# A change to a kernel

A Trainium2 kernel in raw Bass. Each change is traced through the code before it is run; then its result is given, and at the end why.

## The inputs

From the reference program:

~~~python
kernel_name = 'mk_seq_postln_d1_jaxref_r4_17ef04'
~~~

The reference program's inputs, by name, type and shape:

~~~text
L0_attn_x: float32 [32, 512, 256]
L0_attn_Wk: float32 [256, 256]
L0_attn_Wv: float32 [256, 256]
L0_attn_Wr: float32 [256, 256]
L0_attn_Wo: float32 [256, 256]
L0_attn_spatial_decay: float32 [256]
L0_attn_spatial_first: float32 [256]
L0_attn_mix_k: float32 [256]
L0_attn_mix_v: float32 [256]
L0_attn_mix_r: float32 [256]
L0_ffn_attention_mask: float32 [4, 1, 1024, 1024]
L0_ffn_position_ids: int32 [4, 1024]
L0_ffn_router_w: float32 [256, 1]
L0_ffn_router_b: float32 [1]
L0_ffn_wq: float32 [256, 256]
L0_ffn_wk: float32 [256, 256]
L0_ffn_wv: float32 [256, 256]
L0_ffn_wo: float32 [256, 256]
L0_ffn_w1: float32 [256, 1024]
L0_ffn_w2: float32 [1024, 256]
L0_ffn_ln1: float32 [256]
L0_ffn_ln2: float32 [256]
~~~

## The kernel

This version passes the check below. Parts that the changes do not touch are left out, as marked.

~~~python
import concourse.bass as bass
from concourse import mybir
from contextlib import ExitStack
import numpy as np
def rwkv_then_selected_block_kernel(nc, x_chan, w_attn, columns, mask_rows, positions,
                                    router_w, router_b, w_qk, w_v, w_o, w_up, w_down,
                                    out):
    fp32 = mybir.dt.float32
    i32 = mybir.dt.int32
    u32 = mybir.dt.uint32
    ALU = mybir.AluOpType
    ACT = mybir.ActivationFunctionType
    AX = mybir.AxisListType
    P = 128
    B, C, T = x_chan.shape
    CC = C // P
    TJ = T // P
    HALF = C // 4
    EPS = 1e-5
    RING = 4
    DEN_EXP = 32
    LN2 = 0.6931471805599453
    K = T // 8
    KC = K - 1
    NP = B // 2
    H, HD = 16, 16
    F = w_up.shape[1]
# ... lines 28 to 33 stand in the diff
    MB = positions.shape[1] // TJ
    TWO_PI_INV = 0.15915494309189535
    C1, C2, C3 = 6.28125, 0.0019340515136718750, 1.2556659146474e-06
    PI = 3.1415925
    HALF_PI = 1.5707963267948966
    MAGIC = 12582912.0
    NEG = -3.0e38
    ctx = ExitStack()
    with ctx:
        def sb(name, shape, dt=fp32):
            return ctx.enter_context(nc.sbuf_tensor(name, shape, dt))
        def sem(name):
            return ctx.enter_context(nc.semaphore(name))
        wa = sb("wa", [P, 4, CC, C])
        wqk = sb("wqk", [P, CC, 2 * C])
        wv = sb("wv", [P, CC, C])
        wo = sb("wo", [P, CC, C])
        ident = sb("ident", [P, P])
        cols = sb("cols", [P, 4 * CC + 3])
        uw = cols[:, 0:2 * CC].rearrange("p (a c) -> p a c", c=CC)
        gains = cols[:, 2 * CC:4 * CC].rearrange("p (a c) -> p a c", c=CC)
        mix = cols[:, 4 * CC:4 * CC + 3]
        euw = sb("euw", [P, 2, CC])
        ewb = sb("ewb", [P, CC, T])
        rwb = sb("rwb", [P, C])
        rwst = sb("rwst", [P, 8])
        rbb = sb("rbb", [P, 1])
        mhalf = sb("mhalf", [P, 2 * TJ])
        zero_col = sb("zero_col", [P, 1])
        lnbias = sb("lnbias", [P, 2])
        MEAN, VAR, DOT, VE, VN, S1, S2 = range(7)
        stats_all = sb("stats_all", [P, B, TJ, 7])
        weights = sb("weights", [P, TJ, B])
        meansq = sb("meansq", [P, B, TJ])
        tokval = sb("tokval", [P, B, TJ, 4])
        ptok = sb("ptok", [P, MB * TJ], i32)
        kept = sb("kept", [P, 4, C])
        ARENA = 27520
        arena = sb("arena", [P, ARENA])
        top = [0]
        def place(*shape):
            n = 1
            for s in shape:
                n *= s
            a = arena[:, top[0]:top[0] + n]
            top[0] += n
            assert top[0] <= ARENA, top[0]
            if len(shape) == 2:
                a = a.rearrange("p (a b) -> p a b", b=shape[1])
            elif len(shape) == 3:
                a = a.rearrange("p (a b c) -> p a b c", b=shape[1], c=shape[2])
            return a
        def both(*shape):
            return [place(*shape), place(*shape)]
        xt = [place(TJ, C) for _ in range(RING)]
        st6 = both(TJ, 6)
# ... lines 90 to 112 left out
        ps = ctx.enter_context(nc.psum_tensor("ps", [P, 8, 512], fp32))
# ... lines 114 to 176 left out
        mrt = place(TJ, P)
# ... lines 178 to 254 left out
        rope_part = sem("rope_part")
# ... lines 256 to 277 left out
        mt_turned = sem("mt_turned")
        mt_copied = sem("mt_copied")
        mask_picked = sem("mask_picked")
        mall_done = sem("mall_done")
# ... lines 282 to 288 left out
        rope_done = sem("rope_done")
        vblk_done = sem("vblk_done")
        qk_turned = sem("qk_turned")
        qT_done = sem("qT_done")
        kblk_done = sem("kblk_done")
# ... lines 294 to 318 left out
        hn2_turned = sem("hn2_turned")
        h2T_done = sem("h2T_done")
# ... lines 321 to 365 left out
        def pair(n):
            return At(n // RING, n % RING)
# ... lines 368 to 380 left out
            def had(self, d):
                return not isinstance(self.n, int) or self.n >= d
# ... lines 383 to 386 left out
        def _(sp):
# ... lines 388 to 421 left out
            sp.wait_ge(mt_turned, 3)
# ... lines 423 to 426 left out
        def _(pool):
# ... lines 428 to 484 left out
            def gather_mask(q):
                if q >= 6:
                    pool.wait_ge(mt_turned, q - 2)
# ... lines 488 to 497 left out
            def rope_end(q):
                pool.wait_ge(rope_part, q + 1)
# ... lines 500 to 503 left out
                last.then_inc(rope_done, 1)
            def normed2(q):
                pool.wait_ge(rstd2_done, q + 1)
                if q >= 2:
                    pool.wait_ge(hn2_turned, q - 1)
# ... lines 509 to 614 left out
        def _(pe):
            mm = nc.tensor.matmul
            def keep_warm(bank, count):
                for _ in range(count):
                    mm(ps[:, bank, 0:P], ident[:, :], ident[:, :], start=True, stop=True)
# ... lines 620 to 668 left out
                pe.wait_ge(slots_ready, group + 1)
                for j in range(TJ):
                    nc.tensor.transpose(ps[:, bank, col + j * ns:col + (j + 1) * ns], wseq[0][0:ns, j * P:(j + 1) * P], ident[0:ns, 0:ns])
                for h in range(2):
                    last = mm(ps[h * K:(h + 1) * K, bank, col + TJ * ns:col + TJ * ns + ns // 2], thr_rows[0:ns, :], ident[0:ns, h:ns:2], start=True, stop=True)
                last.then_inc(slots_turned, 1)
            def picks(first, past, bank, col):
                pe.wait_ge(oh_made, past)
                for n in range(first, past):
                    at_v = col + (PICK + 32 * tables_of(first)) * (n - first)
                    for j in range(TJ):
                        last = mm(ps[:, bank, at_v:at_v + 16], oh[:, n, j, :], tok_halves[:, 2 * n:2 * n + 2, j, :], start=(j == 0), stop=(j == TJ - 1))
                    for h in range(tables_of(first)):
                        at_t, table = at_v + 16 + 32 * h, min(2 * n + h, MB - 1)
                        for j in range(TJ):
                            last = mm(ps[:, bank, at_t:at_t + 32], oh[:, n, j, :], trig_halves[:, table * TJ + j, :], start=(j == 0), stop=(j == TJ - 1))
                last.then_inc(values_picked, 1)
            def selection(n):
                if n == 19 or 27 <= n <= 30:
                    pe.wait_ge(clamp_done, n + 1)
                if n == 19:
                    weights_turn(0)
                if n == 27:
                    slots_turn(0, 5, 0)
                if 28 <= n <= 29:
                    picks(3 * (n - 28), 3 * (n - 28) + 3, 4, 0)
                if n == 30:
                    weights_turn(1)
            def selection_read(n):
                if n >= 20:
                    pe.wait_ge(w_copied, 1)
                if n >= 28:
                    pe.wait_ge(slots_copied, 1)
                if n >= 29:
                    pe.wait_ge(values_kept, min(n - 28, 2))
                if n >= 31:
                    pe.wait_ge(w_copied, 2)
            pe.wait_ge(ident_made, 2)
            keep_warm(7, 18)
            pe.wait_ge(w_in, 16)
            periods(pe, period)
            last_periods(period, past=B)
            def mask_turn(at):
                pe.wait_ge(mrow_in[at.n % 3], 16 * (at.n // 3 + 1))
                if at.n < 2:
                    pe.wait_ge(num_done, B)
                if at.had(1):
                    pe.wait_ge(mt_copied, at.n)
                if at.had(3):
                    pe.wait_ge(sub_done, at.n - 2)
                for j in range(TJ):
                    last = nc.tensor.transpose(ps[:, 2 + j // 2, 256 + j % 2 * P:256 + (j % 2 + 1) * P],
                                               mrow(at.n)[:, j * P:(j + 1) * P], ident[:, :])
                last.then_inc(mt_turned, 1)
            def mask_pick(at):
                pe.wait_ge(mt_copied, at.n + 1)
# ... lines 725 to 731 stand in the diff
            def project_qk(at):
# ... lines 733 to 739 stand in the diff
                    last = mm(ps[:, qk_bank(at.n), :], hnT[at.par][:, c, :], wqk[:, c, :], start=(c == 0), stop=(c == CC - 1))
                last.then_inc(qk_ready, 1)
            def project_v(at):
                if at.had(3):
                    pe.wait_ge(o_done, at.n - 2)
                for c in range(CC):
                    last = mm(ps[:, 4, 0:C], hnT[at.par][:, c, :], wv[:, c, :], start=(c == 0), stop=(c == CC - 1))
                last.then_inc(v_projected, 1)
            def p_turn(at):
                pe.wait_ge(exp_done, at.n + 1)
                for t in range(4):
                    for c in range(CC):
                        last = nc.tensor.transpose(ps[:, t // 2, (t % 2 * CC + c) * P:(t % 2 * CC + c + 1) * P],
                                                   pr[at.par].rearrange("p h k -> p (h k)")[:, (t * CC + c) * P:(t * CC + c + 1) * P], ident[:, :])
                last.then_inc(p_turned, 1)
            def o_turn(at):
                pe.wait_ge(o_done, at.n + 1)
                selection_b_read(at.n + 3)
                if at.had(1):
                    pe.wait_ge(x1_done, at.n)
                for c in range(CC):
                    last = nc.tensor.transpose(ps[:, 6, c * P:(c + 1) * P], osb[at.par][:, c * P:(c + 1) * P], ident[:, :])
                last.then_inc(o_turned, 1)
            def hn_turn(at):
                pe.wait_ge(hn_made, at.n + 1)
                if at.had(1):
                    pe.wait_ge(hnT_done, at.n)
                if at.had(2):
                    pe.wait_ge(qT_done, at.n - 1)
                    pe.wait_ge(kblk_done, at.n - 1)
                for c in range(CC):
                    last = nc.tensor.transpose(ps[:, 5, c * P:(c + 1) * P], hn[at.par][:, c * P:(c + 1) * P], ident[:, :])
                last.then_inc(hn_turned, 1)
            def scores(at):
                pe.wait_ge(qT_done, at.n + 1)
                pe.wait_ge(kblk_done, at.n + 1)
                if at.had(1):
                    pe.wait_ge(pT_done, at.n)
                pe.wait_ge(mt_copied, min(at.n + 3, NP))
                for b in range(2):
                    for c in range(CC):
                        for t in range(4):
                            rows = slice(32 * t, 32 * t + 32)
                            keys = kblk[at.par][rows, c, :].rearrange("p (h k) -> p h k", h=2)
                            last = mm(ps[b * K:(b + 1) * K, t, c * P:(c + 1) * P].rearrange("p (h k) -> p h k", h=2),
                                      qT[at.par][rows, c, b * K:(b + 1) * K], keys[:, :, b * K:(b + 1) * K], start=True, stop=True)
                last.then_inc(scores_ready, 1)
            def qk_turn(at, hn_before):
                pe.wait_ge(rope_done, at.n + 1)
                pe.wait_ge(hnT_done, hn_before)
                for c in range(4):
                    last = nc.tensor.transpose(ps[:, 5, c * P:(c + 1) * P], rq[at.par][:, c * P:(c + 1) * P], ident[:, :])
                last.then_inc(qk_turned, 1)
            def values(at, v_before):
                pe.wait_ge(pT_done, at.n + 1)
                pe.wait_ge(vblk_done, v_before)
                for b in range(2):
                    for hp in range(H // 2):
                        last = mm(ps[b * K:(b + 1) * K, 4, hp * 34:(hp + 1) * 34], pT[at.par][:, hp % 4 * CC + hp // 4, b * K:(b + 1) * K],
                                  vblk[at.k][:, b, hp * 34:(hp + 1) * 34], start=True, stop=True)
                last.then_inc(pv_ready, 1)
            def project_o(at):
                pe.wait_ge(oT_done, at.n + 1)
                selection_b(at.n + 3)
                for c in range(CC):
                    last = mm(ps[:, 6, 0:C], oT[at.par][:, c, :], wo[:, c, :], start=(c == 0), stop=(c == CC - 1))
# ... lines 806 to 812 stand in the diff
            def selection_b(n):
                if n == 2:
                    picks(6, 8, 6, 256)
                if n == 3:
                    slots_turn(1, 6, 256)
                    weights_turn(2)
                if n == 4:
                    picks(8, 11, 6, 256)
                if n == 6:
                    picks(11, 14, 6, 256)
                if n == 10:
                    slots_turn(2, 6, 256)
                if n == 11:
                    picks(14, NP, 6, 256)
            def selection_b_read(n):
                if n == 3:
                    pe.wait_ge(values_kept, 3)
                if n == 4:
                    pe.wait_ge(slots_copied, 2)
                    pe.wait_ge(w_copied, 3)
                if n == 5:
                    pe.wait_ge(values_kept, 4)
                if n == 7:
                    pe.wait_ge(values_kept, 5)
                if n == 11:
                    pe.wait_ge(slots_copied, 3)
                if n == 12:
                    pe.wait_ge(values_kept, 6)
# ... lines 841 to 882 stand in the diff
            hn_turn(pair(0))
            mask_turn(pair(0))
            project_qk(pair(0))
            project_v(pair(0))
            hn_turn(pair(1))
            mask_pick(pair(0))
            outputs(At(0, B - 1))
            qk_turn(pair(0), 2)
            mask_turn(pair(1))
            mask_pick(pair(1))
            def up(g, first=0, past=FC // 2):
                pe.wait_ge(h2_split, g.n + 1)
                for k in range(first, past):
                    if g.had(1):
                        pe.wait_ge(gelu_done, FC // 2 * (g.n - 1) + k + 1)
                    for h in range(2):
                        chunk = slice((2 * k + h) * P, (2 * k + h + 1) * P)
                        for c in range(CC):
                            for t, (w, x) in enumerate(((wup_hi, h2_hi), (wup_hi, h2_lo), (wup_lo, h2_hi))):
                                last = mm(ps[:, k, h * GP * P:(h + 1) * GP * P], w[:, c, chunk], x[g.par][:, c, :],
                                          start=(c == 0 and t == 0), stop=(c == CC - 1 and t == 2))
                    last.then_inc(up_ready, 1)
            def down(g):
                pe.wait_ge(u_split, g.n + 1)
                u_hi, u_lo = u_of(g)
                if g.had(2):
                    pe.wait_ge(x2_read, GP * (g.n - 1))
                for i in range(GP):
                    for f in range(FC):
                        for t, (x, w) in enumerate(((u_hi, wdn_hi), (u_hi, wdn_lo), (u_lo, wdn_hi))):
                            last = mm(ps[:, 4 + 2 * g.par + i, 0:C], x[:, f, i * P:(i + 1) * P], w[:, f, :],
                                      start=(f == 0 and t == 0), stop=(f == FC - 1 and t == 2))
                    last.then_inc(down_ready, 1)
            def mlp_period(g):
# ... lines 917 to 924 stand in the diff
        def _(act):
            a = nc.scalar
            act.wait_ge(ang_ready, 1)
            a.activation(trt, trn, ACT.Sin).then_inc(sin_done, 1)
            a.preload_act_table_set("natural_log_exp_and_others")
            act.wait_ge(small_in, 3 * 16)
            a.activation(euw[:, :, :], uw, ACT.Exp, scale=1.0 / T).then_inc(eu_made, 1)
            act.wait_ge(consts_made, 4)
            act.wait_ge(w_in, 16)
            a.activation(w1_hi, wa[:, 0:3, 1, :], ACT.Copy).then_inc(w1_rounded, 1)
            def exp_k_of(s):
                act.wait_ge(k_ready, s.n + 1)
                if s.had(1):
                    act.wait_ge(ekv_done, s.n)
                a.activation(ek[:, :, :], psK[:, :, :], ACT.Exp).then_inc(ek_done, 1)
                a.activation(psK[:, :, :], psK[:, :, :], ACT.Exp).then_inc(ekp_done, 1)
            def exp_r_of(s):
                act.wait_ge(r_ready, s.n + 1)
                a.activation(psR[:, :, :], psR[:, :, :], ACT.Exp, scale=-1.0).then_inc(er_done, 1)
            def ln_den_of(s):
                act.wait_ge(den_done, s.n + 1)
                if s.had(2):
                    act.wait_ge(g_ready, s.n - 1)
                a.activation(ld[s.par][:, :, :], den[s.par][:, :, :], ACT.Ln, scale=2.0 ** -DEN_EXP).then_inc(ld_done, 1)
            def ln_gate_of(s):
                act.wait_ge(clamp_done, s.n + 1)
                a.activation(er[s.par][:, :, :], er[s.par][:, :, :], ACT.Ln, bias=1.0).then_inc(ls_done, 1)
            def reciprocal_of(s):
                act.wait_ge(sum_done, s.n + 1)
                a.activation(ld[s.par][:, :, :], ld[s.par][:, :, :], ACT.Exp, scale=-1.0, bias=lnbias[:, 0:1]).then_inc(rec_done, 1)
            def differences_scaled(s):
                act.wait_ge(diff_made, s.n + 1)
                if s.had(2):
                    act.wait_ge(r_ready, s.n - 1)
                for m in range(3):
                    a.activation(xm[s.par][:, m, :], diff[:, :], ACT.Copy, scale=mix[:, m:m + 1])
                a.activation(x1_hi[s.par], xc[s.k][:, 1, :], ACT.Copy).then_inc(scaled, 1)
            def evacuation_of(s):
                act.wait_ge(y_ready, s.n + 1)
                if s.had(RING):
                    act.wait_ge(row_out[s.k], 16 * s.i)
                a.activation(xt[s.k][:, :, :], psY[:, :, :], ACT.Copy).then_inc(y_read, 1)
            def variances_of(s):
                act.wait_ge(aggr_done, s.n + 1)
                a.activation(stat[s.par][:, :, VE], stat[s.par][:, :, VAR], ACT.Copy, bias=EPS)
                a.activation(stat[s.par][:, :, VN], stat[s.par][:, :, VAR], ACT.Copy, scale=1.0 + EPS / 4, bias=EPS * EPS / 4)
                a.activation(stat[s.par][:, :, MEAN], stat[s.par][:, :, MEAN], ACT.Copy, scale=-1.0).then_inc(t2_done, 1)
            def logs_of(s):
                act.wait_ge(t2_done, s.n + 1)
                if s.had(2):
                    act.wait_ge(rows_done, s.n - 1)
                a.activation(stat[s.par][:, :, S1:S2 + 1], stat[s.par][:, :, VE:VN + 1], ACT.Ln).then_inc(logs_done, 1)
            def roots_of(s):
                act.wait_ge(logs_done, s.n + 1)
                a.activation(stat[s.par][:, :, S1:S2 + 1], stat[s.par][:, :, S1:S2 + 1], ACT.Exp, scale=-0.5).then_inc(s2_done, 1)
            def rows_of(s):
# ... lines 981 to 991 left out
            def hnT_copy(at):
                act.wait_ge(hn_turned, at.n + 1)
                if at.had(2):
                    act.wait_ge(v_projected, at.n - 1)
                for c in range(CC):
                    last = a.activation(hnT[at.par][:, c, :], ps[:, 5, c * P:(c + 1) * P], ACT.Copy, scale=gains[:, 0, c:c + 1])
                last.then_inc(hnT_done, 1)
            def period(at):
# ... lines 1000 to 1017 left out
                if isinstance(at.n, int) and at.n == B - 1:
                    hnT_copy(pair(0))
# ... lines 1020 to 1025 left out
            def v_copy(at):
# ... lines 1027 to 1029 left out
                for b in range(2):
                    for h in range(2):
                        dst = vblk[at.k][h * K:(h + 1) * K, b, :].rearrange("p (n d) -> p n d", d=34)[:, :, h * HD:(h + 1) * HD]
                        src = ps[b * K:(b + 1) * K, 4, 0:C].rearrange("p (n d) -> p n d", d=2 * HD)[:, :, h * HD:(h + 1) * HD]
                        last = a.activation(dst, src, ACT.Copy)
                last.then_inc(vblk_done, 1)
            def exp_p(at):
                act.wait_ge(sub_done, at.n + 1)
                if at.n == 0:
                    act.wait_ge(zeros_made, 2 * RING + 2)
                if at.had(2):
                    act.wait_ge(p_turned, at.n - 1)
                a.activation(pr[at.par][:, :, 0:KC], sc[:, :, 0:KC], ACT.Exp).then_inc(exp_done, 1)
            def q_copy(at):
                act.wait_ge(qk_turned, at.n + 1)
                if at.had(2):
                    act.wait_ge(scores_ready, at.n - 1)
                a.activation(qT[at.par].rearrange("p c k -> p (c k)"), ps[:, 5, 0:CC * P], ACT.Copy).then_inc(qT_done, 1)
            def k_copy(at):
                for h in range(2):
                    last = a.activation(kblk[at.par][:, :, h * P:(h + 1) * P], ps[:, 5, CC * P:2 * CC * P].rearrange("p (c k) -> p c k", c=CC),
                                        ACT.Copy, scale=bm[:, h:h + 1])
                last.then_inc(kblk_done, 1)
            def pT_copy(at):
                act.wait_ge(p_turned, at.n + 1)
                if at.had(2):
                    act.wait_ge(pv_ready, at.n - 1)
                a.activation(pT[at.par].rearrange("p n k -> p (n k)"), ps[:, 0:2, :].rearrange("p b k -> p (b k)"), ACT.Copy).then_inc(pT_done, 1)
            def oT_copy(at):
                act.wait_ge(o_turned, at.n + 1)
                a.activation(oT[at.par].rearrange("p c k -> p (c k)"), ps[:, 6, 0:C], ACT.Copy).then_inc(oT_done, 1)
            def norm2_of(at):
                act.wait_ge(x1_done, at.n + 1)
                a.activation(squares, x1[:, at.n, :], ACT.Square, accum_out=norm2[at.par][:, 0:1]).then_inc(ssq2_done, 1)
                act.wait_ge(ssq2_done, at.n + 1)
                a.activation(norm2[at.par][:, 1:2], norm2[at.par][:, 0:1], ACT.Ln, scale=1.0 / C, bias=lnbias[:, 1:2]).then_inc(ln2_done, 1)
                act.wait_ge(ln2_done, at.n + 1)
                a.activation(norm2[at.par][:, 2:3], norm2[at.par][:, 1:2], ACT.Exp, scale=-0.5).then_inc(rstd2_done, 1)
            def weight_rounded(n):
                hi = (wup_hi, wdn_hi)[n // 2]
                part = slice(1024 * (n % 2), 1024 * (n % 2 + 1))
                act.wait_ge(w_staged, 16 * (n // 2 + 1))
                if n == 2:
                    act.wait_ge(mask_picked, NP)
                a.activation(hi.rearrange("p c o -> p (c o)")[:, part], w_stage[:, part], ACT.Copy).then_inc(w_rounded, 1)
            def mask_keep(at):
                act.wait_ge(mask_picked, at.n + 1)
                for b in range(2):
                    block = slice(b * K, (b + 1) * K)
                    last = a.activation(mall[block, at.n, :], ps[block, mask_bank(at.n), 384 + b * K:384 + (b + 1) * K], ACT.Copy)
                last.then_inc(mall_done, 1)
            def h2T_copy(at):
                act.wait_ge(hn2_turned, at.n + 1)
                for c in range(CC):
                    last = a.activation(h2T[:, c, bass.ts(at.n, P)], ps[:, 7, c * P:(c + 1) * P], ACT.Copy, scale=gains[:, 1, c:c + 1])
                last.then_inc(h2T_done, 1)
            def gelu_of(g):
                if g.had(2):
                    act.wait_ge(u_split, g.n - 1)
# ... lines 1089 to 1102 stand in the diff
                    a.preload_act_table(ACT.Gelu_apprx_tanh)
                    gelu_of(At(0, 0, 2))
                if 2 <= n < NP + 2:
                    pT_copy(pair(n - 2))
                if n < NP:
                    v_copy(at)
                if n == 1:
                    variances_of(At(0, B - 1))
                    rows_of(At(0, B - 3))
                    logs_of(At(0, B - 1))
                    rows_of(At(0, B - 2))
# ... lines 1114 to 1130 stand in the diff
            last_periods(period, past=B)
            act.wait_ge(bm_made, 1)
            act.wait_ge(zeros_made, 2 * RING)
            reciprocal_of(At(0, B - 1))
            hnT_copy(pair(1))
            v_copy(pair(0))
            variances_of(At(0, B - 2))
            rows_of(At(0, B - 4))
            logs_of(At(0, B - 2))
            roots_of(At(0, B - 2))
            mask_keep(pair(0))
            evacuation_of(At(0, B - 1))
            q_copy(pair(0))
            k_copy(pair(0))
            mask_keep(pair(1))
            for n in range(1, NP + 4):
                if n == 4:
                    rms_of(2)
                att_period(n)
            for g in range(1, NG):
                gelu_of(At(g // 2, g % 2, 2))
        @block.vector
        def _(dve):
            v = nc.vector
            for k in range(RING):
                v.memset(xs[k][0:HALF, 0:1], 0.0).then_inc(edges_zero, 1)
                v.memset(xs[k][HALF:P, T - 1:T], 0.0).then_inc(edges_zero, 1)
            v.memset(aa[:, :, 0:1], 0.0).then_inc(first_col, 1)
            v.memset(bb[:, :, 0:1], 0.0).then_inc(first_col, 1)
            n_chain = [0]
            def link(ins):
                n_chain[0] += 1
                ins.then_inc(dve_chain, 1)
                dve.wait_ge(dve_chain, n_chain[0])
            HF = HD // 2
            dve.wait_ge(inv_made, HD // 2)
            dve.wait_ge(pos_in, 16)
            link(v.tensor_copy(trt[:, 0, 0:MB * TJ], ptok[:, :]))
            link(v.tensor_tensor(ang.rearrange("p (n d) -> p n d", d=HF), trt[:, 0, 0:MB * TJ].unsqueeze(2).to_broadcast([P, MB * TJ, HF]),
                                 inv[:, :].unsqueeze(1).to_broadcast([P, MB * TJ, HF]), ALU.mult))
            v.tensor_scalar(trn[:, 0, :], ang, TWO_PI_INV, 0.25, ALU.mult, ALU.add)
            link(v.tensor_scalar(trn[:, 1, :], ang, TWO_PI_INV, None, ALU.mult))
            link(v.tensor_scalar(trn, trn, MAGIC, MAGIC, ALU.add, ALU.subtract))
            twice = ang.unsqueeze(1).to_broadcast([P, 2, NT])
            link(v.scalar_tensor_tensor(trt, trn, -C1, twice, ALU.mult, ALU.add))
            link(v.scalar_tensor_tensor(trt, trn, -C2, trt, ALU.mult, ALU.add))
            link(v.scalar_tensor_tensor(trt, trn, -C3, trt, ALU.mult, ALU.add))
            link(v.tensor_scalar(trt[:, 0, :], trt[:, 0, :], HALF_PI, None, ALU.add))
            v.tensor_scalar(trn, trt, PI, -PI, ALU.min, ALU.max).then_inc(ang_ready, 1)
            dve.wait_ge(small_in, 3 * 16)
            dve.wait_ge(chan_in[0], 48)
            v.tensor_tensor(diff[:, :], xc[0][:, 0, :], xs[0][:, :], ALU.subtract).then_inc(diff_made, 1)
            dve.wait_ge(diff_made, 1)
            for m, done in enumerate((None, scaled, mixed)):
                last = v.scalar_tensor_tensor(xm[0][:, m, :], diff[:, :], mix[:, m:m + 1], xs[0][:, :], ALU.mult, ALU.add)
                if done is not None:
# ... lines 1187 to 1410 left out
            def mask_copy(at):
                dve.wait_ge(mt_turned, at.n + 1)
                if at.n == 0:
                    dve.wait_ge(sum_done, B - 1)
                if at.had(1):
                    dve.wait_ge(mask_picked, at.n)
                v.tensor_copy(mrt.rearrange("p (a c) k -> p a (c k)", a=2), ps[:, 2:4, 256:512]).then_inc(mt_copied, 1)
            def softmax_in(at):
                dve.wait_ge(scores_ready, at.n + 1)
                dve.wait_ge(mall_done, at.n + 1)
# ... lines 1421 to 1431 left out
            def rope(at):
# ... lines 1433 to 1435 left out
                if at.had(1):
                    dve.wait_ge(rope_done, at.n)
# ... lines 1438 to 1445 left out
                last.then_inc(rope_part, 1)
# ... lines 1447 to 1467 left out
                    for q in range(8, 11):
                        one_hot(q)
                if n == 5:
                    keep_values(8, 11, 6, 256, 4)
                if n == 6:
                    top_round(2, 1)
                if n == 7:
                    keep_values(11, 14, 6, 256, 5)
                if n == 8:
                    top_round(2, 5)
                if n == 9:
                    top_round(2, 7)
                if n == 10:
                    slots_chosen(2, 1)
                if n == 11:
                    slots_copied_of(2, 6, 256)
                    one_hot(14)
                    one_hot(15)
                if n == 12:
                    keep_values(14, NP, 6, 256, 6)
            def selection_late(n):
                if n == 1:
                    top_round(1, 4)
                    top_round(1, 5)
                    token_halves(1)
                if n == 2:
                    top_round(1, 6)
                    top_round(1, 7)
                    slots_chosen(1, 0)
                    token_weights(2)
                if n == 4:
                    top_round(2, 0)
                    token_halves(2)
                if n == 5:
                    for q in range(11, 14):
                        one_hot(q)
                if n == 6:
                    top_round(2, 2)
                if n == 7:
                    top_round(2, 3)
                    top_round(2, 4)
                if n == 8:
                    top_round(2, 6)
                if n == 9:
                    slots_chosen(2, 0)
                if n == 12:
                    v.tensor_copy(sel[:, 0, :], slotval[:, :, 1])
                    link(v.tensor_tensor(sel[:, 1, :], slotval[:, :, 1], thr[:, :], ALU.is_gt))
                    v.tensor_scalar(sel[:, 1, :], sel[:, 1, :], -1.0, 2.0, ALU.mult, ALU.add)
            def split_h2(g):
                dve.wait_ge(h2T_done, GP * (g.n + 1))
                if g.had(2):
                    dve.wait_ge(up_ready, FC // 2 * (g.n - 1))
                full = h2T[:, :, bass.ts(g.n, GP * P)]
                v.tensor_copy(h2_hi[g.par], full).then_inc(h2_rounded, 1)
                dve.wait_ge(h2_rounded, g.n + 1)
# ... lines 1524 to 1530 stand in the diff
                selection_early(n)
                if 1 <= n < NP + 1:
                    softmax_in(pair(n - 1))
                if 2 <= n < NP + 2:
                    output_of(pair(n - 2))
                if 3 <= n < NP + 3:
                    residual(pair(n - 3))
                selection_late(n)
                if n == NP:
                    split_h2(At(0, 0, 2))
                    split_h2(At(0, 1, 2))
            mask_copy(pair(0))
            rope(pair(0))
            one_hot(6)
            one_hot(7)
            top_round(1, 2)
            top_round(1, 3)
            mask_copy(pair(1))
            statistics_of(At(0, B - 1))
            for n in range(1, NP + 4):
                att_period(n)
            def split_u(g):
                dve.wait_ge(gelu_done, FC // 2 * (g.n + 1))
                u_hi, u_lo = u_of(g)
                if g.n == NG - 1:
                    dve.wait_ge(up_ready, FC // 2 * NG)
                elif g.had(1):
                    dve.wait_ge(down_ready, GP * g.n)
                v.tensor_copy(u_hi, uT[g.par]).then_inc(u_rounded, 1)
                dve.wait_ge(u_rounded, g.n + 1)
                v.tensor_tensor(u_lo, uT[g.par], u_hi.bitcast(fp32), ALU.subtract).then_inc(u_split, 1)
            def mlp_period(g):
                if g.back(-2).below(NG):
                    split_h2(g.back(-2))
                if g.back(-1).below(NG):
                    shares(g.back(-1))
                    split_u(g.back(-1))
                if g.n < NG - 1:
                    finish(g, range(GP))
                else:
                    for i in range(GP):
                        finish(g, range(i, i + 1))
            def shares(g):
                own = slice(GP * g.n, GP * g.n + GP)
                if g.had(2):
                    dve.wait_ge(outr_ready, GP * (g.n - 1))
                weight, rest_of = (sel[:, i, own].unsqueeze(2).to_broadcast([P, GP, C]) for i in range(2))
                v.tensor_tensor(share[g.par], xsel_group(g.n), rest_of, ALU.mult)
                v.tensor_tensor(x2[g.par], x1[:, own, :], weight, ALU.mult).then_inc(x2_weighted, 1)
                dve.wait_ge(x2_weighted, g.n + 1)
                v.tensor_tensor(share[g.par], share[g.par], x2[g.par], ALU.add).then_inc(share_done, 1)
                dve.wait_ge(share_done, g.n + 1)
            def finish(g, part):
                f, past = fst[:, g.par, :, :], GP * g.n + part.stop
                for i in part:
# ... lines 1586 to 1631 left out
~~~

## The check

Each version is built for the chip and then run in the instruction-level simulator with its race detector on. The run must end, and the outputs must be finite and agree with the reference within bounds. A version can fail by a data race, a semaphore race, a deadlock, NaN or inf, wrong values, a read of memory that it has not written, or a refusal by the build. The simulator fills memory that was never written with NaN and refuses most reads of bytes that still belong to an earlier tile.

## Change 1, to the kernel above

~~~diff
--- before.py
+++ after.py
@@ -28,6 +28,7 @@
     FC = F // P
     GP = 2
     NG = NP // GP
+    MASK_ACT = 13
     SEQS = ((0, 16), (16, 28), (28, 32))
     SA = 16
     S = 1024
@@ -725,7 +726,7 @@
                 if at.had(1):
                     pe.wait_ge(mall_done, at.n)
                 if at.n >= 2:
-                    pe.wait_ge(rope_done, at.n)
+                    pe.wait_ge(rope_part, at.n)
                 for j in range(TJ):
                     last = mm(ps[:, mask_bank(at.n), 384:512], mrt[:, j, :], oh32[:, at.n, j, :], start=(j == 0), stop=(j == TJ - 1))
                 last.then_inc(mask_picked, 1)
@@ -733,7 +734,9 @@
                 pe.wait_ge(hnT_done, at.n + 1)
                 if at.had(1):
                     pe.wait_ge(mall_done, at.n + 1)
-                    pe.wait_ge(rope_done, at.n)
+                    pe.wait_ge(rope_part, at.n)
+                if at.n >= 5:
+                    pe.wait_ge(h2T_done, at.n - 4)
                 if at.n == 1:
                     pe.wait_ge(y_read, B)
                 for c in range(CC):
@@ -806,7 +809,10 @@
                 last.then_inc(o_projected, 1)
             def hn2_turn(at, q_before):
                 pe.wait_ge(hn2_made, at.n + 1)
-                pe.wait_ge(rope_done, q_before)
+                pe.wait_ge(rope_part, q_before)
+                pe.wait_ge(mall_done, min(q_before + 1, NP))
+                if at.had(1):
+                    pe.wait_ge(h2T_done, at.n)
                 for c in range(CC):
                     last = nc.tensor.transpose(ps[:, 7, c * P:(c + 1) * P], hn2[at.par][:, c * P:(c + 1) * P], ident[:, :])
                 last.then_inc(hn2_turned, 1)
@@ -841,42 +847,48 @@
             def att_period(n):
                 at = pair(n)
                 if n + 1 < NP:
+                    mask_turn(pair(n + 1))
+                project_qk(at)
+                if 2 <= n:
+                    p_turn(pair(n - 2))
+                project_v(at)
+                if 3 <= n:
+                    o_turn(pair(n - 3))
+                scores(pair(n - 1))
+                if n + 1 < NP:
                     hn_turn(pair(n + 1))
-                    mask_turn(pair(n + 1))
-                if n < NP:
-                    project_qk(at)
-                if 2 <= n < NP + 2:
+                    mask_pick(pair(n + 1))
+                if 2 <= n:
+                    values(pair(n - 2), n + 1)
+                if 4 <= n:
+                    hn2_turn(pair(n - 4), n + 1)
+                qk_turn(at, min(n + 2, NP))
+                if 3 <= n:
+                    project_o(pair(n - 3))
+                if n == 2:
+                    selection_b(n)
+            def closing_period(n):
+                if n < NP + 2:
                     p_turn(pair(n - 2))
-                if n < NP:
-                    project_v(at)
-                if 3 <= n < NP + 3:
+                if n < NP + 3:
                     o_turn(pair(n - 3))
-                if n >= NP:
-                    pe.wait_ge(qT_done, NP)
-                    pe.wait_ge(kblk_done, NP)
-                    keep_warm(5, 10)
-                if 1 <= n < NP + 1:
+                pe.wait_ge(qT_done, NP)
+                pe.wait_ge(kblk_done, NP)
+                keep_warm(5, 10)
+                if n == NP:
                     scores(pair(n - 1))
-                if n < NP:
-                    qk_turn(at, min(n + 2, NP))
-                if n + 1 < NP:
-                    mask_pick(pair(n + 1))
-                if 4 <= n:
-                    hn2_turn(pair(n - 4), min(n + 1, NP))
-                if 2 <= n < NP + 2:
-                    values(pair(n - 2), min(n + 1, NP))
-                if 4 <= n:
-                    pe.wait_ge(h2T_done, n - 3)
+                hn2_turn(pair(n - 4), NP)
+                if n < NP + 2:
+                    values(pair(n - 2), NP)
+                pe.wait_ge(h2T_done, n - 3)
                 if n == NP + 2:
                     up(At(0, 0, 2), 2, 4)
-                if 3 <= n < NP + 3:
+                if n < NP + 3:
                     project_o(pair(n - 3))
                 if n == NP + 1:
                     pe.wait_ge(w_split, 4)
                     pe.wait_ge(pT_done, NP)
                     up(At(0, 0, 2), 0, 2)
-                if n == 2:
-                    selection_b(n)
             pe.wait_ge(w2_in, 3 * 16)
             pe.wait_ge(clamp_done, B)
             pe.wait_ge(den_done, B)
@@ -917,8 +929,10 @@
                 if g.back(-1).below(NG):
                     up(g.back(-1))
                 down(g)
-            for n in range(1, NP + 4):
+            for n in range(1, NP):
                 att_period(n)
+            for n in range(NP, NP + 4):
+                closing_period(n)
             pe.wait_ge(w_split, 8)
             by_twos(pe, NG, mlp_period)
         @block.scalar
@@ -1089,14 +1103,18 @@
                 for k in range(FC // 2):
                     act.wait_ge(up_ready, FC // 2 * g.n + k + 1)
                     a.activation(uT[g.par][:, 2 * k:2 * k + 2, :].rearrange("p f n -> p (f n)"), ps[:, k, :], ACT.Gelu_apprx_tanh).then_inc(gelu_done, 1)
+            def mask_copy(at):
+                act.wait_ge(mt_turned, at.n + 1)
+                act.wait_ge(mask_picked, at.n)
+                a.activation(mrt.rearrange("p (a c) k -> p a (c k)", a=2), ps[:, 2:4, 256:512], ACT.Copy).then_inc(mt_copied, 1)
             def att_period(n):
                 at = pair(n)
-                if n + 1 < NP:
-                    hnT_copy(pair(n + 1))
                 if n == 2:
                     rows_of(At(0, B - 1))
                 if n == 4:
                     first_part_over(act)
+                if 2 <= n + 1 < MASK_ACT:
+                    mask_copy(pair(n + 1))
                 if 4 <= n:
                     norm2_of(pair(n - 4))
                 if n == NP + 3:
@@ -1114,17 +1132,16 @@
                     roots_of(At(0, B - 1))
                 if 3 <= n < NP + 3:
                     oT_copy(pair(n - 3))
-                if n < NP:
-                    q_copy(at)
-                    k_copy(at)
-                if 4 <= n:
-                    act.wait_ge(hn2_turned, n - 3)
                 if n + 1 < NP:
+                    hnT_copy(pair(n + 1))
                     mask_keep(pair(n + 1))
                 if 4 <= n:
                     h2T_copy(pair(n - 4))
                 if 1 <= n < NP + 1:
                     exp_p(pair(n - 1))
+                if n < NP:
+                    q_copy(at)
+                    k_copy(at)
                 if n in (10, 11, 15, 16):
                     weight_rounded({10: 0, 11: 1, 15: 2, 16: 3}[n])
             periods(act, period)
@@ -1524,7 +1541,7 @@
                 v.tensor_tensor(h2_lo[g.par], full, h2_hi[g.par].bitcast(fp32), ALU.subtract).then_inc(h2_split, 1)
             def att_period(n):
                 at = pair(n)
-                if n + 1 < NP:
+                if MASK_ACT <= n + 1 < NP:
                     mask_copy(pair(n + 1))
                 if n < NP:
                     rope(at)
~~~

### Trace

1. Hunks, in order.
 - `MASK_ACT = 13`: a constant.
 - `mask_pick`, `project_qk`: `rope_done` becomes `rope_part`; `project_qk` gains `h2T_done >= n-4` for n >= 5.
 - `hn2_turn` (bank 7): `rope_part`, plus `mall_done` and `h2T_done`.
 - PE `att_period` is reordered and split into `att_period` (1..15) and `closing_period` (16..19). Banks 0-7 are concerned.
 - ACT gains `mask_copy` (PSUM banks 2,3 to `mrt`, increments `mt_copied`) for pairs 2..12.
 - ACT period: `hnT_copy` moves after `oT_copy`, `q_copy`/`k_copy` after `exp_p`; the separate `hn2_turned` wait goes.
 - DVE `mask_copy` in the loop runs only for pairs 13..15.

2. Legality of the new ACT instruction. It reads `ps[:, 2:4, 256:512]` as fp32 and writes `mrt` in SBUF; ScalarE may read PSUM. `pT_copy` has the same form over banks 0:2. Shapes are [P,2,256] on both sides. `mrt` is placed before the engine blocks. The Trainium skill lists copy as a filler present in every activation table set, so the copy forces no particular set. Legal.

3. Does splitting `mt_copied` over two engines make a semaphore race? DVE does copies 0 and 1. ACT copy 2 waits `mt_turned >= 3`; PE `mask_turn(2)` first waits `mt_copied >= 2`. So increment 3 follows increments 1 and 2. At the handover, ACT copy 12 is increment 13; DVE copy 13 waits `mt_turned >= 14`, and `mask_turn(13)` waits `mt_copied >= 13`. Every increment follows the one before through PE. Pairs covered: 0,1 / 2..12 / 13..15, each once. Closed by `pe.wait_ge(mt_copied, at.n)`.

4. Is `mrt` overwritten while read? ACT copy n+1 in period n waits `mask_picked >= n+1`, so `mask_pick(n)` is complete. `mask_pick(n+1)` waits `mt_copied >= n+2`. Both directions close.

5. Can ACT now collide in banks 2,3? `scores(n-1)` writes banks 0-3 and waits `mt_copied >= min(n+2, NP)`, which is the copy of pair n+1 just turned. DVE's score reader for pair n-2 must be over before `mask_turn(n+1)`: that waits `sub_done >= n-1`. With n=5: turn 6 waits `sub_done` 4 (pairs 0..3), scores 4 waits `mt_copied` 7. For n=1 no scores exist yet, and DVE's copy 1 is covered by `mt_copied >= 2`. The body of `softmax_in` is left out; the `sub_done` wait, already in the passing kernel, is what guards its bank reads. Closed.

6. Is `rope_part` enough where `rope_done` was? `rope_done` is incremented by Pool, which the Trainium skill bars from PSUM, so only the DVE part can read the qk bank. `rope_part` sits on `last` in the DVE function, and VectorE is a strict FIFO. `project_qk(n)` also follows `qk_turn(n-1)` in PE order, which waits `rope_done >= n`. The reuse of Pool's SBUF data is thus still held by `qk_turn`. Lines 1438-1445 are left out, so the exact PSUM reads inside rope are not visible.

7. Bank 7, where `hn2_turn` writes. The bodies of `qk_bank` and `mask_bank` are left out; take the hardest case, all sharing bank 7.
 - n=4: `project_qk(4)`, rope 4, `mask_pick(5)` waits `rope_part >= 5`; `hn2_turn(0, 5)` waits `rope_part >= 5` and `mall_done >= 6`, so pair 5's `mask_keep` has read.
 - n=5: `project_qk(5)` waits `h2T_done >= 1`, so `h2T_copy(0)` has read; `mask_pick(6)` follows it.
 - n=15: `hn2_turn(11, 16)` waits `mall_done >= 16`, `h2T_done >= 11`.
 Reader against reader: `mask_keep(n+1)` on ACT follows `rope_part >= n+1` through `mask_pick`. `h2T_copy` follows the same through `hn2_turn`. Closed without the removed ACT `hn2_turned` wait, since `h2T_copy` carries its own.

8. Bank 5 after the reorder. `hn_turn(n+1)` waits `qT_done >= n` and `kblk_done >= n`: `q_copy(n-1)` and `k_copy(n-1)` have read. `qk_turn(n, min(n+2, NP))` waits for `hnT_copy(n+1)`. ACT now runs `hnT_copy(n+1)` before `q_copy(n)`, matching PE. `hnT` reuse waits `v_projected >= n`. `closing_period` keeps the waits before `keep_warm(5, 10)`.

9. Bank 4 early: `project_v(1)` must follow `v_copy(0)`. `project_qk(1)` waits `mall_done >= 2`; ACT issues `mask_keep(1)` after `v_copy(0)` in its strict FIFO. `project_v(2)` follows `hnT_done >= 3`, whose copy now comes after `v_copy(1)`. From n=3, `values(n-3, n)` has waited `vblk_done >= n`. Closed.

10. Bank 6. `o_turn(n-3)` waits `x1_done >= n-3` and the selection reads; `project_o` waits `oT_done`, then calls `selection_b(n)`, then multiplies. The n=2 call stays at the period's end, as before. Order inside bank 6 is unchanged.

11. Deadlock, period n=6. PE: `mask_turn(7)` needs `mt_copied` 7 (ACT period 5) and `sub_done` 5 (DVE 5). `project_qk(6)` needs `hnT_done` 7, `mall_done` 7, `rope_part` 6, `h2T_done` 2, all from period 5. ACT: `mask_copy(7)` needs `mt_turned` 8 and `mask_picked` 7 (PE 5); `norm2_of(2)` needs `x1_done` 3, from `project_o(2)` in period 5. PE `p_turn(4)` needs `exp_done` 5; ACT `pT_copy(4)` follows. `scores(5)` needs `pT_done` 5 and `mt_copied` 8, both earlier in ACT's queue. ACT `v_copy(6)`, `oT_copy(3)` follow `project_v(6)` and `o_turn(3)`. Then `hn_turn(7)` feeds `hnT_copy(7)`, `mask_pick(7)` feeds `mask_keep(7)`, and `hn2_turn(2)` needs `mall_done` 8, available before ACT reaches `h2T_copy(2)`. `exp_p(5)` needs DVE `softmax_in(5)`, fed by `scores(5)`; `q_copy(6)` needs `qk_turned` 7, which waits on nothing later in ACT. No cycle.

12. Ends. n=1: `mask_turn(2)`, `project_qk(1)`, `project_v(1)`, `scores(0)` need `mt_copied` 3 and `qT_done` 1; ACT's copy 2 is first in its loop. n=12..14: DVE copies before `rope(n)`, needing only `mask_turn(n+1)`, PE's first item. n=16: `scores(15)` needs `mt_copied` 16, given by copy 15. `hn2_turn(12, NP)` needs `mall_done` 16 and `h2T_done` 12, both done by ACT 15.

13. Does Pool's order break it? Its period order is left out. `rope_end` needs only `rope_part`, `normed2(n-4)` only `rstd2_done` from early in ACT's period n and an older `hn2_turned`. Even if a later `hn` producer waited for `hn_turned >= n+2`, `hn_turn(n+1)` waits on no `rope_done` of period n. The visible mask gather only waits `mt_turned`, now earlier.

14. Weighing: no printed line yields a fault. The riskiest new access is ACT's read of banks 2,3 into `mrt`; `mask_turn`'s `sub_done` wait, `scores`' `mt_copied` wait and ACT's `mask_picked` wait close it. The next is bank 7, closed by the added `mall_done` and `h2T_done` waits. The remaining doubt is in the omitted Pool order and bank functions. The forecast is a pass.

Verdict before the run: it passes the check (chance of passing: 82 in 100).

### Result

The version passed the check. It also gave the right result on a Trainium2 chip.

## Why change 1 passed

A near version failed with a data race:

~~~text
PsumBankConflict: PSUM bank conflict (core 0): PE WRITE(ps) and the earlier Activation READ(ps) both use PSUM bank 7, partitions 0-31, and nothing orders them: the earlier instruction is Activation instruction #715 and engine PE is only synchronized with Activation instructions through #711.
Prior Instruction I-6103 : ACT Activation wait:S[mask_picked]>=6 out=[dt.float32@arena_set+11696:[[27520, 64], [1, 64]]] in=[dt.float32@ps_set+3968:[[4096, 64], [1, 64]], 0, 1, 0] func=ActivationFunctionType.Copy 
[cut]
~~~

From that version to this one:

~~~diff
--- before.py
+++ after.py
@@ -811,4 +811,5 @@
                 pe.wait_ge(hn2_made, at.n + 1)
                 pe.wait_ge(rope_part, q_before)
+                pe.wait_ge(mall_done, min(q_before + 1, NP))
                 if at.had(1):
                     pe.wait_ge(h2T_done, at.n)
~~~

The tightest place is PSUM bank 7 in PE's `hn2_turn`. The unchanged `mask_keep` reads columns 384 onward of a mask bank there, while `hn2_turn` writes `ps[:, 7, c * P:(c + 1) * P]`.

In the earlier kernel ACT issued `act.wait_ge(hn2_turned, n - 3)` before `mask_keep(pair(n + 1))`, so the read came after the PE write. This change drops that wait, so the opposite order must be enforced: `pe.wait_ge(mall_done, min(q_before + 1, NP))`.

The near version lacks exactly that line. Its message names an ACT Copy after `mask_picked>=6`, at offset 3968 = 7 × 512 + 384. That is `mask_keep` of pair 5, so that pair's mask bank is 7. The PE writer is not named; likely it is `hn2_turn(pair(0), 5)` in period 4, where the added line waits `mall_done >= 6`.

The columns differ, but the message objects to the shared bank. The Trainium skill's PSUM page gives the rule: accesses by two engines must be ordered per bank and 32-partition quadrant, not per address.

Removing the line has not been run on a chip; the full version gave the right result there.

The trace in hindsight. Step 7 decided it, with the right numbers: `hn2_turn(0, 5)` waits `mall_done >= 6`. Its closing reason is incomplete: "Closed without the removed ACT `hn2_turned` wait, since `h2T_copy` carries its own". The removed wait also stood before `mask_keep`, and the `mall_done` wait replaces that order.

Step 12 is false in "needing only `mask_turn(n+1)`". The DVE copy of pair n+1 also waits `mask_picked >= n+1`, met by `mask_pick(n)` in period n-1, so its conclusion stands.

Step 13's "needs only" claims about Pool rested on left-out lines. Step 7 assumed the mask bank; the message confirms bank 7 for pair 5. The pass settles that the unseen Pool order does not deadlock in the simulated run.

To carry over. When a change drops a wait that placed one engine's PSUM read after another engine's write to the same bank, list every read behind that wait. Check that each of them still waits for the write itself, as `h2T_copy` does, or that the writer now waits for it, even where the columns differ.
